# A change to a kernel

A Trainium2 kernel in raw Bass. Each change is traced through the code before it is run; then its result is given, and at the end why.

## The inputs

From the reference program:

~~~python
kernel_name = 'mk_adj_resnorm_d2_adj_r2_8bcbf5'
~~~

The reference program's inputs, by name, type and shape:

~~~text
x: float32 [512, 128]
adj: int32 [512, 512]
L0_gnn_edge_table: float32 [262144, 128]
L0_gnn_w_ih: float32 [384, 128]
L0_gnn_w_hh: float32 [384, 128]
L0_gnn_b_ih: float32 [384]
L0_gnn_b_hh: float32 [384]
L1_gnn_W: float32 [4, 128, 32]
L1_gnn_a: float32 [4, 64, 1]
~~~

## The kernel

This version passes the check below. Parts that the changes do not touch are left out, as marked.

~~~python
from contextlib import ExitStack
import concourse.bass as bass
from concourse import mybir
F32 = mybir.dt.float32
F16 = mybir.dt.float16
BF16 = mybir.dt.bfloat16
U32 = mybir.dt.uint32
I32 = mybir.dt.int32
ALU = mybir.AluOpType
ACT = mybir.ActivationFunctionType
P = 128
EPS = 1e-5
# ... lines 13 to 16 left out
def build_gnn(nc, x, adj, edge_table, w_ih, w_hh, b_ih, b_hh, w_gat, a_gat, out):
    N, H = x.shape
    Q = N // P
    NH, _, D = w_gat.shape
    G = 4
# ... lines 22 to 27 stand in the diff
    NGROUP = N // G
    assert H == P and NH * D == H and Q == 4
    with ExitStack() as ctx:
        def sb(name, shape, dt=F32):
            return ctx.enter_context(nc.sbuf_tensor(name, shape, dt))
        def ps(name, shape, dt=F32):
            return ctx.enter_context(nc.psum_tensor(name, shape, dt))
        def sem(name):
            return ctx.enter_context(nc.semaphore(name))
        x_sb = sb("x_sb", [P, Q, H])
        x_il = sb("x_il", [P, Q, H])
        adj_i = sb("adj_i", [P, Q, N], I32)
# ... lines 40 to 60 stand in the diff
        vals = sparse_area[:, 0:NC * (H + NH)].rearrange("p (c f) -> p c f", c=NC)
        zmax_f = sparse_area[0:NH, NC * (H + NH):NC * (H + NH) + S]
        zmax = sparse_area[0:NH, NC * (H + NH) + S:NC * (H + NH) + 2 * S]
# ... lines 64 to 66 left out
        iota_s = sb("iota_s", [P, S], F16)
        node_id = sb("node_id", [P, Q])
        slot_half = sb("slot_half", [P, NC])
# ... lines 70 to 76 stand in the diff
        xres = y
        ones_adj = sb("ones_adj", [P, N], F16)
        prefix = sb("prefix", [P, Q, N], F16)
# ... lines 80 to 91 left out
        colhot = sb("colhot", [P, Q, S], F16)
        rowhotT = sb("rowhotT", [P, NC, N])
        sgn = sb("sgn", [P, 2, N], F16)
        cnt = sb("cnt", [P, NC])
        row1 = sb("row1", [P, NC])
        row0 = sb("row0", [P, NC])
# ... lines 98 to 103 stand in the diff
        jrow = sb("jrow", [P, S], F16)
        rrow = sb("rrow", [NH, S + 2])
        newrow = sb("newrow", [NH, S + 1])
        edge = sb("edge", [P, NC, H])
        xg = sb("xg", [P, NC, H])
        eprod = sb("eprod", [P, NC, H])
# ... lines 110 to 115 left out
        z_sb = sb("z_sb", [P, NC, NH])
        z2 = sb("z2", [P, NC, NH])
        p_edge = sb("p_edge", [P, NC, NH])
        dinv = sb("dinv", [P, Q, NH])
        g_r = sb("g_r", [P, Q, H])
# ... lines 121 to 126 stand in the diff
        mhalf = sb("mhalf", [P, Q])
        rstd = sb("rstd", [P, Q])
# ... lines 129 to 135 stand in the diff
        m1 = sb("m1", [P, NH])
        nmax = sb("nmax", [P, NH])
        e_sb = T_buf[:].rearrange("p b g f -> p (b g f)")[:, NH * N:2 * NH * N].rearrange("p (n j) -> p n j", n=NH)
        p_sb = prod[:].rearrange("p b g f -> p (b g f)")[:, 0:NH * N].rearrange("p (n j) -> p n j", n=NH)
# ... lines 140 to 146 stand in the diff
        ps_t = [ps(f"ps_t{k}", [P, 4, P]) for k in range(2)]
# ... lines 148 to 162 stand in the diff
        s_const = sem("s_const"); s_biasrow = sem("s_biasrow"); s_abd = sem("s_abd")
        s_wide = sem("s_wide"); s_wa = sem("s_wa"); s_wacp = sem("s_wacp")
        s_adjf = sem("s_adjf"); s_neg = sem("s_neg")
        s_tp = sem("s_tp"); s_tc = sem("s_tc")
        s_prod = sem("s_prod"); s_acol = sem("s_acol"); s_agg = sem("s_agg"); s_aggc = sem("s_aggc")
        s_gate = sem("s_gate"); s_rz = sem("s_rz"); s_dv = sem("s_dv"); s_nn = sem("s_nn"); s_npre = sem("s_npre")
# ... lines 169 to 175 stand in the diff
        s_rr = sem("s_rr"); s_rrc = sem("s_rrc"); s_xg = sem("s_xg"); s_xgc = sem("s_xgc")
        s_edge = [sem(f"s_edge{c}") for c in range(NC)]
        s_ep = sem("s_ep"); s_rT = sem("s_rT"); s_aggs = sem("s_aggs"); s_aggT = sem("s_aggT")
        s_emp = sem("s_emp"); s_er = sem("s_er"); s_erc = sem("s_erc"); s_new = sem("s_new")
        s_uv3 = sem("s_uv3"); s_z = sem("s_z"); s_zs = sem("s_zs"); s_zT = sem("s_zT"); s_zm = sem("s_zm"); s_mT = sem("s_mT")
        s_hg = sem("s_hg"); s_mean = sem("s_mean"); s_meanc = sem("s_meanc"); s_ze = sem("s_ze"); s_pe = sem("s_pe")
        s_vals = sem("s_vals"); s_num = sem("s_num"); s_ds = sem("s_ds"); s_dd = sem("s_dd"); s_pl = sem("s_pl")
        s_o = sem("s_o"); s_out = sem("s_out")
        x_v = x.rearrange("(p q) h -> p q h", q=Q)
# ... lines 185 to 188 left out
        def batch(b):
            return slice(b * BS, (b + 1) * BS)
        @block.sync
# ... lines 192 to 199 stand in the diff
                for b in range(NBUF):
                    sp.dma_start(T_buf[:, b], T_v[b * G:(b + 1) * G].rearrange("i p f -> p i f")).then_inc(s_T[b], 16)
                with sp.Fori(0, NGROUP // NBUF - 1) as it:
                    for b in range(NBUF):
                        sp.wait_ge(s_prod, it * NBUF + b + 1)
                        src = T_v[bass.ds((it * NBUF + b + NBUF) * G, G)].rearrange("i p f -> p i f")
                        sp.dma_start(T_buf[:, b], src).then_inc(s_T[b], 16)
            sp.wait_ge(s_o, 1)
            sp.dma_start(out_v, out_sb[:]).then_inc(s_out, 16)
            sp.wait_ge(s_out, 16)
        @block.gpsimd
        def _(pool):
            nc.gpsimd.memset(ident[:], 0.0).then_inc(s_const, 1)
            nc.gpsimd.memset(headmask[:], 1.0).then_inc(s_const, 1)
            nc.gpsimd.memset(upper16[:], 0.0).then_inc(s_const, 1)
            nc.gpsimd.iota(iota_s[:], [[1, S]], base=0, channel_multiplier=0,
                           allow_small_or_imprecise_dtypes=True).then_inc(s_iota, 1)
            nc.gpsimd.iota(node_id[:], [[1, Q]], base=0, channel_multiplier=Q,
                           allow_small_or_imprecise_dtypes=True).then_inc(s_iota, 1)
            nc.gpsimd.iota(slot_id[:], [[P, NC]], base=0, channel_multiplier=1,
                           allow_small_or_imprecise_dtypes=True).then_inc(s_iota, 1)
            pool.wait_ge(s_const, 3)
            nc.gpsimd.affine_select(out=ident[:], in_=ident[:], compare_op=ALU.not_equal, fill=1.0, base=0,
                                    pattern=[[-1, P]], channel_multiplier=1).then_inc(s_const, 1)
            nc.gpsimd.affine_select(out=headmask[:], in_=headmask[:], compare_op=ALU.is_ge, fill=0.0, base=0,
                                    pattern=[[-D, NH]], channel_multiplier=1).then_inc(s_const, 1)
            nc.gpsimd.affine_select(out=upper16[:], in_=upper16[:], compare_op=ALU.is_ge, fill=1.0, base=0,
                                    pattern=[[-1, P]], channel_multiplier=1).then_inc(s_const, 1)
            pool.wait_ge(s_const, 6)
            nc.gpsimd.affine_select(out=headmask[:], in_=headmask[:], compare_op=ALU.is_ge, fill=0.0, base=D - 1,
                                    pattern=[[D, NH]], channel_multiplier=-1).then_inc(s_const, 1)
            pool.wait_ge(s_xi, 16)
            nc.gpsimd.tensor_copy(x3[:, 0], x_il[:]).then_inc(s_x3, 1)
            pool.wait_ge(s_x3, 1)
            nc.gpsimd.tensor_tensor(xres[:], x_il[:], x3[:, 0], ALU.subtract).then_inc(s_x3, 1)
            pool.wait_ge(s_x3, 2)
            nc.gpsimd.tensor_copy(x3[:, 1], xres[:]).then_inc(s_x3, 1)
            pool.wait_ge(s_x3, 3)
            nc.gpsimd.tensor_tensor(x3[:, 2], xres[:], x3[:, 1], ALU.subtract).then_inc(s_x3, 1)
            for b in range(NB):
                pool.wait_ge(s_idx, b + 1)
                for c in range(b * B, (b + 1) * B):
# ... lines 242 to 251 stand in the diff
                pool.wait_ge(s_adjT, Q)
                with pool.Fori(0, NGROUP // 2) as it:
                    for par in range(2):
                        pool.wait_ge(s_agg, it * 2)
                        src = adjT[:].rearrange("p j (q i) -> p j q i", q=Q)[:, :, :, bass.ds(it * 2 + par, 1)]
                        nc.gpsimd.tensor_copy(acol[:, par].unsqueeze(3), src).then_inc(s_acol, 1)
            for k in range(2):
                pool.wait_ge(s_var, k + 1)
# ... lines 260 to 285 stand in the diff
            def count(b):
                for c in range(b * B, (b + 1) * B):
                    act.wait_ge(s_sel, c + 1)
                    nc.scalar.activation(sgn[:, c % 2, 0:N - 1], sel_bank[c % 2][:, 0:N - 1], ACT.Sign, scale=-1.0,
                                         bias=slot_half[:, c:c + 1], accum_out=cnt[:, c:c + 1])
                    nc.scalar.copy(row1[:, c:c + 1], sel_bank[c % 2][:, N - 1:N]).then_inc(s_cnt, 1)
# ... lines 292 to 312 stand in the diff
            nc.scalar.copy(aggT[:].rearrange("h t p -> h (t p)"), agg_bank).then_inc(s_aggT, 1)
            sparse = act.value_load(flag[0:1, 0:1], min_val=0, max_val=1)
            with act.If(sparse == 0):
                for j in range(Q):
                    act.wait_ge(s_adjTp, j + 1)
                    nc.scalar.copy(adjT[:, j], ps_t[j % 2][:].rearrange("p q i -> p (q i)")).then_inc(s_adjT, 1)
                with act.Fori(0, NGROUP // 2) as it:
                    for par in range(2):
                        act.wait_ge(s_agg, it * 2 + par + 1)
                        dst = aggT[:].rearrange("h t p -> h (t p)")[:, bass.ds((it * 2 + par) * G, G)]
                        nc.scalar.copy(dst, ps_ab[par][:, 0:G]).then_inc(s_aggc, 1)
            act.wait_ge(s_gate, 1)
            nc.scalar.activation(g_r[:], ps_gate[0][:], ACT.Tanh, scale=0.5).then_inc(s_rz, 1)
            nc.scalar.activation(g_z[:], ps_gate[1][:], ACT.Tanh, scale=0.5).then_inc(s_rz, 1)
            act.wait_ge(s_npre, 1)
# ... lines 328 to 385 stand in the diff
                for c in range(b * B, (b + 1) * B):
                    if c >= 2:
                        pe.wait_ge(s_cnt, c - 1)
                    for q in range(Q):
                        mm = nc.tensor.matmul(sel_bank[c % 2], rowhot[:, q, c * P:(c + 1) * P], pos[:, q],
                                              start=(q == 0), stop=(q == Q - 1))
# ... lines 392 to 420 stand in the diff
            def aggregate(b):
                for c in range(b * B, (b + 1) * B):
                    pe.wait_ge(s_rT, c + 1)
                    pe.wait_ge(s_ep, c + 1)
                    mm = nc.tensor.matmul(agg_bank, eprod[:, c], rowhotT[:, c], start=(c == 0), stop=(c == NC - 1))
# ... lines 426 to 453 stand in the diff
                pe.wait_ge(s_aggT, 1)
                for j in range(Q):
                    if j >= 2:
                        pe.wait_ge(s_adjT, j - 1)
# ... lines 458 to 460 left out
                    mm.then_inc(s_adjTp, 1)
# ... lines 462 to 473 left out
            for k in range(3):
                for q in range(Q):
                    mm = nc.tensor.matmul(ps_gate[k][:, q], aggT[:, q], wT[:, k], start=False, stop=(q == Q - 1))
            mm.then_inc(s_gate, 1)
            pe.wait_ge(s_x1, 1)
            for q in range(Q):
                mm = nc.tensor.transpose(ps_t[0][:, q], x1[:, q], ident[:])
# ... lines 481 to 491 stand in the diff
                for n in range(NH):
# ... lines 493 to 499 stand in the diff
                        if n >= 2:
                            pe.wait_ge(s_ptc, t * NH + n - 1)
                        for j in range(Q):
                            mm = nc.tensor.transpose(ps_t[n % 2][:, j], p_sb[:, n, j * P:(j + 1) * P], ident[:])
# ... lines 504 to 509 left out
            with pe.Else():
                pe.wait_ge(s_uv3, 1)
                for b in range(NB):
                    for c in range(b * B, (b + 1) * B):
# ... lines 514 to 517 left out
                                             start=(q == 0), stop=False)
                        for q in range(Q):
                            mm = nc.tensor.matmul(at, colhot[:, q, c * P:(c + 1) * P],
# ... lines 521 to 530 stand in the diff
                        mm = nc.tensor.transpose(zT_bank[b][0:NH, (c - b * B) * P:(c - b * B + 1) * P], z2[:, c], ident[:])
                    mm.then_inc(s_zT, 1)
# ... lines 533 to 550 stand in the diff
                    pe.wait_ge(s_vals, c // B + 1)
                    for q in range(Q):
                        nc.tensor.matmul(num_bank[q // 2][:, q % 2], rowhotT[:, c].rearrange("s (p q) -> s q p", q=Q)[:, q],
# ... lines 554 to 559 left out
        def _(dve):
            chain = [0]
            def link(ins):
                chain[0] += 1
                ins.then_inc(s_dv, 1)
                dve.wait_ge(s_dv, chain[0])
            nc.vector.memset(ones_adj[:], 1.0).then_inc(s_c16, 1)
            nc.vector.memset(ones16[:], 1.0).then_inc(s_c16, 1)
            nc.vector.memset(ones_f[:], 1.0).then_inc(s_c16, 1)
# ... lines 569 to 573 left out
            nc.vector.memset(rrow[:, 0:1], -1.0)
            nc.vector.memset(rrow[:, S + 1:S + 2], -1.0)
            dve.wait_ge(s_bias, 32)
            for k in range(2):
                nc.vector.tensor_tensor(bias_row[:, k], bias_in[:, 0, k:k + 1].broadcast_to([1, Q, H]),
# ... lines 579 to 591 stand in the diff
                t = nc.vector.tensor_tensor_scan(prefix[:, q], ones_adj[:], adj_i[:, q], 0.0, ALU.mult, ALU.add)
            link(t)
            link(nc.vector.tensor_copy(deg16, prefix[:, :, N - 1]))
            nc.vector.tensor_reduce(sums[:, 1:2], deg16, AX, ALU.add).then_inc(s_sum, 1)
# ... lines 596 to 598 left out
            nc.vector.tensor_copy(base[:], ps_b[:, 0:Q]).then_inc(s_basec, 1)
            dve.wait_ge(s_basec, 1)
            def row_onehot(b):
                for q in range(Q):
                    nc.vector.tensor_scalar(is_ge[:, q], iota_s[:, batch(b)], base[:, q:q + 1], None, ALU.is_ge)
                    t = nc.vector.tensor_scalar(is_lt[:, q], iota_s[:, batch(b)], cum[:, q:q + 1], None, ALU.is_lt)
# ... lines 605 to 610 stand in the diff
            nc.vector.tensor_scalar(pos[:, :, N - 1], node_id[:], 1.0, None, ALU.add).then_inc(s_pos, 1)
            def edge_index(b):
                cs = slice(b * B, (b + 1) * B)
                dve.wait_ge(s_cnt, (b + 1) * B)
                link(nc.vector.tensor_scalar(rowoff[:, cs], row1[:, cs], float(N), (N - 1) / 2 - N, ALU.mult, ALU.add))
# ... lines 616 to 621 stand in the diff
                link(nc.vector.tensor_scalar(row0[:, cs], row1[:, cs], -1.0, None, ALU.add))
            def col_onehot(b):
                dve.wait_ge(s_jrc, b + 1)
                for q in range(Q):
                    t = nc.vector.tensor_scalar(colhot[:, q, batch(b)], jrow[:, batch(b)], node_id[:, q:q + 1], None,
                                                ALU.is_equal)
                t.then_inc(s_col, 1)
            def row_onehot_T(b):
                for c in range(b * B, (b + 1) * B):
# ... lines 631 to 668 stand in the diff
                dve.wait_ge(s_xi, 16)
                with dve.Fori(0, NGROUP // NBUF) as it:
                    for b in range(NBUF):
                        dve.wait_ge(s_T[b], it * 16 + 16)
                        dve.wait_ge(s_agg, it * NBUF)
                        xb = x_il[:].rearrange("p q h -> p (q h)").unsqueeze(1).broadcast_to([P, G, Q * H])
                        nc.vector.tensor_tensor(prod[:, b % 2], T_buf[:, b], xb, ALU.mult).then_inc(s_prod, 1)
            dve.wait_ge(s_rz, 1)
# ... lines 677 to 687 stand in the diff
                link(t)
                for q in range(Q):
                    t = nc.vector.bn_aggr(mv[:, q], st6[:, q])
                link(t)
                nc.vector.tensor_scalar(epsv[:], mv[:, :, 1], EPS, None, ALU.add).then_inc(s_var, 1)
                dve.wait_ge(s_rstd, k)
                for q in range(Q):
                    t = nc.vector.tensor_scalar(dst[:, q], src[:, q], mv[:, q, 0:1], rstd[:, q:q + 1],
                                                ALU.subtract, ALU.mult)
# ... lines 697 to 703 stand in the diff
                with dve.Fori(0, Q) as t:
                    at = [0]
                    per = 5 + NH
# ... lines 707 to 711 left out
                    for n in range(NH):
                        ins = nc.vector.tensor_tensor(vm[:, n], ps_v[n][:].rearrange("p q h -> p (q h)"),
# ... lines 714 to 724 left out
                    for n in range(NH):
                        dve.wait_ge(s_pt, t * NH + n + 1)
                        nc.vector.tensor_copy(pT[:, n], ps_t[n % 2][:]).then_inc(s_ptc, 1)
                    dve.wait_ge(s_p, t * NH + NH)
                    nc.vector.reciprocal(rinv[:], rsum[:]).then_inc(s_ri, 1)
                    dve.wait_ge(s_ri, t + 1)
# ... lines 731 to 734 left out
            with dve.Else():
# ... lines 736 to 738 left out
                    ins.then_inc(s_ds, 1)
                    dve.wait_ge(s_ds, steps[0])
                slink(nc.vector.tensor_copy(uv3[:, :, :, 0], u_sb[:]))
# ... lines 742 to 747 stand in the diff
                nc.vector.scalar_tensor_tensor(z2[:], z_sb[:], SLOPE, z_sb[:], ALU.mult, ALU.max).then_inc(s_zs, 1)
                for b in range(NB):
                    dve.wait_ge(s_zT, b + 1)
                    first = 0.0 if b == 0 else zmax_f[:, b * BS - 1:b * BS]
                    slink(nc.vector.tensor_tensor_scan(zmax_f[:, batch(b)], newrow[:, batch(b)], zT_bank[b][0:NH, 0:BS],
                                                       first, ALU.add, ALU.max))
                nc.vector.tensor_tensor_scan(zmax[:, ::-1], newrow[:, S:0:-1], zmax_f[:, ::-1],
                                             0.0, ALU.add, ALU.max).then_inc(s_zm, 1)
                dve.wait_ge(s_mT, 1)
                nc.vector.tensor_tensor(z_sb[:], z2[:], z_bank[:, 0:NC * NH].rearrange("p (c n) -> p c n", c=NC),
                                        ALU.subtract).then_inc(s_ze, 1)
                dve.wait_ge(s_pe, 1)
                for b in range(NB):
                    cs = slice(b * B, (b + 1) * B)
# ... lines 762 to 797 left out
~~~

## The check

Each version is built for the chip and then run in the instruction-level simulator with its race detector on. The run must end, and the outputs must be finite and agree with the reference within bounds. A version can fail by a data race, a semaphore race, a deadlock, NaN or inf, wrong values, a read of memory that it has not written, or a refusal by the build. The simulator fills memory that was never written with NaN and refuses most reads of bytes that still belong to an earlier tile. The race detector takes semaphore waits and drains, with what follows from them, as order. Queue order serves between TensorE's matmuls and transposes, except in the row-tile case below; on another engine it does not order a compute instruction's write after an earlier compute instruction's read, whatever the distance. It also counts as data races, when nothing orders them, two engines on one PSUM bank and 32-partition quadrant, reads included; two matmuls from different row tiles of one tiling mode into one bank and quadrant; and two Pool instructions in which different Q7 cores both read or both write the same 16 partitions, the cores being counted from each operand's start partition. A wait on an engine's compute instruction covers its earlier compute instructions. Most reads of SBUF or PSUM bytes last written under another tensor's name are refused, padding included.

## Change 1, to the kernel above

~~~diff
--- before.py
+++ after.py
@@ -22,6 +22,7 @@
     NBUF = 2
     NC = 9
     B = 3
+    BPE = 1
     NB = NC // B
     S = NC * P
     BS = B * P
@@ -40,21 +41,21 @@
         wih_sb = sb("wih_sb", [P, 3, H])
         whh_sb = sb("whh_sb", [P, 3, H])
         bias_in = sb("bias_in", [1, 2, 3, H])
-        wg_sb = sb("wg_sb", [P, NH, D])
+        wcat = sb("wcat", [P, H + 2 * NH])
         a_col = sb("a_col", [P, 2])
         ident = sb("ident", [P, P])
         ones_row = sb("ones_row", [1, P])
         bias_row = sb("bias_row", [1, 4, Q, H])
         headmask = sb("headmask", [P, NH])
-        colhot32 = sb("colhot32", [P, Q, S])
-        dense_area = colhot32[:].rearrange("p q s -> p (q s)")
-        adj_f = dense_area[:, 0:Q * N].rearrange("p (q j) -> p q j", q=Q)
-        negm = dense_area[:, Q * N:2 * Q * N].rearrange("p (q j) -> p q j", q=Q)
+        adj_f_all = sb("adj_f", [P, Q, N])
+        adj_f = adj_f_all[:]
+        negm_all = sb("negm", [P, Q, N])
+        negm = negm_all[:]
         adjT = sb("adjT", [P, Q, N])
         xT = sb("xT", [P, Q, P])
         wT = sb("wT", [P, 7, P])
         a_bd = sb("a_bd", [P, 2, NH])
-        wa = sb("wa", [P, 2 * NH])
+        wa = wcat[:, H:H + 2 * NH]
         wa_wide = sb("wa_wide", [P, NH, P])
         T_buf = sb("T_buf", [P, NBUF, G, Q * H])
         sparse_area = T_buf[:].rearrange("p b g f -> p (b g f)")
@@ -70,7 +71,7 @@
         upper16 = sb("upper16", [P, P], F16)
         ones16 = sb("ones16", [P, P], F16)
         ident16 = sb("ident16", [P, P], F16)
-        mean_col = sb("mean_col", [P, 1])
+        mean_col = sb("mean_col", [P, 1], BF16)
         ones_f = sb("ones_f", [P, P])
         x3 = sb("x3", [P, 3, Q, H], BF16)
         y = sb("y", [P, Q, H])
@@ -98,6 +99,8 @@
         slot_id = sb("slot_id", [P, NC])
         rowoff = sb("rowoff", [P, NC])
         eidx_f = sb("eidx_f", [P, NC])
+        sidx_f = sb("sidx_f", [P, NC])
+        sidx = sb("sidx", [P, NC], U32)
         eidx = sb("eidx", [P, NC], U32)
         jcast = sb("jcast", [P, NC, P], F16)
         rcast = sb("rcast", [P, NC, NH], F16)
@@ -121,6 +124,7 @@
         g_z = sb("g_z", [P, Q, H])
         g_n = sb("g_n", [P, Q, H])
         g_t = sb("g_t", [P, Q, H])
+        g_t2 = sb("g_t2", [P, Q, H])
         st6 = sb("st6", [P, Q, 6])
         mv = sb("mv", [P, Q, 2])
         epsv = sb("epsv", [P, Q])
@@ -129,7 +133,9 @@
         x1 = sb("x1", [P, Q, H])
         x1T = sb("x1T", [P, Q, P])
         x1T_il = x1T[:].rearrange("h t p -> h (t p)").rearrange("h (s q) -> h q s", q=Q)
-        h_sb = sb("h_sb", [P, Q, H])
+        h3 = sb("h3", [P, 3, Q, H], BF16)
+        hres = y
+        h_sb = g_t
         u_sb = sb("u_sb", [P, Q, 2 * NH])
         vm = T_buf[:].rearrange("p b g f -> p (b g f)")[:, 0:NH * N].rearrange("p (n j) -> p n j", n=NH)
         vmax = sb("vmax", [P, NH])
@@ -140,7 +146,7 @@
         rsum = sb("rsum", [P, NH])
         rinv = sb("rinv", [P, NH])
         pT = prod[:].rearrange("p b g f -> p (b g f)")[:, NH * N:2 * NH * N].rearrange("p (n q i) -> p n q i", n=NH, q=Q)
-        hp = sb("hp", [P, Q, H])
+        hp = g_t2
         out_sb = g_n
         ps_gate = [ps(f"ps_gate{k}", [P, Q, H]) for k in range(4)]
         ps_v = ps_gate
@@ -148,15 +154,19 @@
         ps_a = ps("ps_a", [P, Q, P])
         ps_b = ps("ps_b", [P, 512])
         sel_bank = [ps_t[k][:].rearrange("p q i -> p (q i)") for k in range(2)]
-        xg_bank = [ps_a[:].rearrange("p q i -> p (q i)"), ps_gate[3][:].rearrange("p q h -> p (q h)")]
+        xg_bank = ps_a[:].rearrange("p q i -> p (q i)")
+        rrow_bank = sel_bank
+        proj_bank = [t.rearrange("p q f -> p (q f)")[:, 0:2 * (H + 2 * NH)].rearrange("p (q f) -> p q f", q=2)
+                     for t in (ps_a[:], ps_gate[1][:])]
         agg_bank = ps_b[:]
         z_bank = ps_gate[0][:].rearrange("p q h -> p (q h)")
         zT_bank = [ps_t[0][:].rearrange("p q i -> p (q i)"), ps_t[1][:].rearrange("p q i -> p (q i)"),
+                   ps_b[:]]
+        hg_bank = [ps_gate[2][:].rearrange("p q h -> p (q h)"), ps_gate[3][:].rearrange("p q h -> p (q h)"),
                    ps_gate[1][:].rearrange("p q h -> p (q h)")]
-        hg_bank = [ps_gate[2][:].rearrange("p q h -> p (q h)"), ps_gate[3][:].rearrange("p q h -> p (q h)"), ps_b[:]]
         num_bank = [ps_t[k][:].rearrange("p q i -> p (q i)")[:, 0:2 * (H + NH)].rearrange("p (q f) -> p q f", q=2)
                     for k in range(2)]
-        row_bank = ps_gate[2][:].rearrange("p q h -> p (q h)")
+        row_bank = ps_gate[3][:].rearrange("p q h -> p (q h)")
         ps_ab = [ps_a[:].rearrange("p q i -> p (q i)"), ps_b[:]]
         s_x = sem("s_x"); s_xi = sem("s_xi"); s_adj = [sem(f"s_adj{q}") for q in range(Q)]; s_w = sem("s_w"); s_bias = sem("s_bias"); s_ac = sem("s_ac")
         s_T = [sem(f"s_T{b}") for b in range(NBUF)]
@@ -169,7 +179,7 @@
         s_var = sem("s_var"); s_rstd = sem("s_rstd"); s_x1 = sem("s_x1")
         s_h = sem("s_h"); s_hc = sem("s_hc"); s_v = sem("s_v")
         s_e = sem("s_e"); s_p = sem("s_p"); s_pt = sem("s_pt"); s_ptc = sem("s_ptc"); s_att = sem("s_att")
-        s_slot = sem("s_slot"); s_hnc = sem("s_hnc"); s_basec = sem("s_basec"); s_adjTp = sem("s_adjTp"); s_adjT = sem("s_adjT"); s_x1T = sem("s_x1T"); s_uc = sem("s_uc"); s_ri = sem("s_ri"); s_iota = sem("s_iota"); s_c16 = sem("s_c16"); s_x3 = sem("s_x3"); s_scan = sem("s_scan"); s_sq = sem("s_sq")
+        s_slot = sem("s_slot"); s_whh = sem("s_whh"); s_sidx = sem("s_sidx"); s_xs = [sem(f"s_xs{c}") for c in range(NC)]; s_h3 = sem("s_h3"); s_hres = sem("s_hres"); s_hnc = sem("s_hnc"); s_basec = sem("s_basec"); s_adjTp = sem("s_adjTp"); s_adjT = sem("s_adjT"); s_x1T = sem("s_x1T"); s_uc = sem("s_uc"); s_ri = sem("s_ri"); s_iota = sem("s_iota"); s_c16 = sem("s_c16"); s_x3 = sem("s_x3"); s_scan = sem("s_scan"); s_sq = sem("s_sq")
         s_sum = sem("s_sum"); s_base = sem("s_base"); s_tot = sem("s_tot"); s_flag = sem("s_flag"); s_pos = sem("s_pos")
         s_hn = sem("s_hn"); s_row = sem("s_row"); s_sel = sem("s_sel"); s_cnt = sem("s_cnt"); s_idx = sem("s_idx")
         s_cast = sem("s_cast"); s_jr = sem("s_jr"); s_jrc = sem("s_jrc"); s_col = sem("s_col"); s_c32 = sem("s_c32")
@@ -192,8 +202,9 @@
         def _(sp):
             for q in range(Q):
                 sp.dma_start(adj_i[:, q], adj_v[:, q]).then_inc(s_adj[q], 16)
+            sp.dma_start(whh_sb[:], w_hh.rearrange("(g p) h -> p g h", p=P)).then_inc(s_whh, 16)
             sp.dma_start(wih_sb[:], w_ih.rearrange("(g p) h -> p g h", p=P)).then_inc(s_w, 16)
-            sp.dma_start(whh_sb[:], w_hh.rearrange("(g p) h -> p g h", p=P)).then_inc(s_w, 16)
+            sp.dma_start(x_il[:], x_v).then_inc(s_xi, 16)
             sp.wait_ge(s_flag, 1)
             sparse = sp.value_load(flag[0:1, 0:1], min_val=0, max_val=1)
             with sp.If(sparse == 0):
@@ -242,10 +253,12 @@
                     nc.gpsimd.indirect_dma_start(
                         out=edge[:, c], out_offset=None, in_=edge_table,
                         in_offset=bass.IndirectOffsetOnAxis(ap=eidx[:, c:c + 1], axis=0)).then_inc(s_edge[c], 16)
-            pool.wait_ge(s_col, NB)
-            for q in range(Q):
-                t = nc.gpsimd.tensor_copy(colhot32[:, q], colhot[:, q])
-            t.then_inc(s_c32, 1)
+                if b >= BPE:
+                    pool.wait_ge(s_sidx, b - BPE + 1)
+                    for c in range(b * B, (b + 1) * B):
+                        nc.gpsimd.indirect_dma_start(
+                            out=xg[:, c], out_offset=None, in_=x,
+                            in_offset=bass.IndirectOffsetOnAxis(ap=sidx[:, c:c + 1], axis=0)).then_inc(s_xs[c], 16)
             pool.wait_ge(s_flag, 1)
             sparse = pool.value_load(flag[0:1, 0:1], min_val=0, max_val=1)
             with pool.If(sparse == 0):
@@ -260,26 +273,24 @@
                 nc.gpsimd.tensor_tensor(rstd[:], epsv[:], mhalf[:], ALU.pow).then_inc(s_rstd, 1)
         @block.scalar
         def _(act):
-            act.dma_start(x_sb[:], x.rearrange("(t p) h -> p t h", p=P)).then_inc(s_x, 16)
-            act.dma_start(x_il[:], x_v).then_inc(s_xi, 16)
-            act.dma_start(wg_sb[:], w_gat.rearrange("n p d -> p n d")).then_inc(s_w, 16)
             act.dma_start(bias_in[:, 0], b_ih.rearrange("(a g h) -> a g h", a=1, g=3)).then_inc(s_bias, 16)
             act.dma_start(bias_in[:, 1], b_hh.rearrange("(a g h) -> a g h", a=1, g=3)).then_inc(s_bias, 16)
+            act.dma_start(x_sb[:], x.rearrange("(t p) h -> p t h", p=P)).then_inc(s_x, 16)
+            act.dma_start(wcat[:, 0:H].rearrange("p (n d) -> p n d", n=NH), w_gat.rearrange("n p d -> p n d"))\
+                .then_inc(s_w, 16)
             with nc.allow_non_contiguous_dma(reason="256 attention weights"):
                 for n in range(NH):
                     act.dma_start(a_col[n * D:(n + 1) * D, :],
                                   a_gat[n, :, 0].rearrange("(k d) -> d k", k=2)).then_inc(s_ac, 16)
             act.wait_ge(s_tp, 1)
             nc.scalar.copy(xT[:], ps_t[0][:]).then_inc(s_tc, 1)
-            act.wait_ge(s_tp, 2)
-            nc.scalar.copy(wT[:, 0:4], ps_t[1][:]).then_inc(s_tc, 1)
-            act.wait_ge(s_tp, 3)
-            nc.scalar.copy(wT[:, 4:7], ps_t[0][:, 0:3]).then_inc(s_tc, 1)
-            act.wait_ge(s_wa, 1)
-            nc.scalar.copy(wa[:], ps_b[:, 0:2 * NH]).then_inc(s_wacp, 1)
             for q in range(Q):
                 act.wait_ge(s_adj[q], 16)
             nc.scalar.activation(rowhotT[:, 0:Q], adj_i[:], ACT.Square, accum_out=sums[:, 0:1]).then_inc(s_sq, 1)
+            act.wait_ge(s_tp, 2)
+            nc.scalar.copy(wT[:, 4:7], ps_t[1][:, 0:3]).then_inc(s_tc, 1)
+            act.wait_ge(s_tp, 3)
+            nc.scalar.copy(wT[:, 0:4], ps_a[:]).then_inc(s_tc, 1)
             act.wait_ge(s_hn, 1)
             nc.scalar.copy(hn_sb[:], ps_gate[3][:]).then_inc(s_hnc, 1)
             act.wait_ge(s_slot, 1)
@@ -292,21 +303,23 @@
             def keep_jrow(b):
                 act.wait_ge(s_jr, b + 1)
                 nc.scalar.copy(jrow[:, batch(b)], row_bank[:, 0:BS]).then_inc(s_jrc, 1)
-            def keep_xg_rrow(b):
+            def keep_xg(b):
                 act.wait_ge(s_xg, b + 1)
-                nc.scalar.copy(xg[:, b * B:(b + 1) * B].rearrange("p c h -> p (c h)"), xg_bank[b % 2][:, 0:BS])\
+                nc.scalar.copy(xg[:, b * B:(b + 1) * B].rearrange("p c h -> p (c h)"), xg_bank[:, 0:BS])\
                     .then_inc(s_xgc, 1)
-                act.wait_ge(s_rr, b + 1)
-                nc.scalar.copy(rrow[:, 1 + b * BS:1 + (b + 1) * BS], row_bank[0:NH, 0:BS]).then_inc(s_rrc, 1)
             count(0)
+            act.wait_ge(s_wa, 1)
+            nc.scalar.copy(wa, ps_b[:, 0:2 * NH]).then_inc(s_wacp, 1)
             count(1)
             keep_jrow(0)
             count(2)
-            keep_xg_rrow(0)
+            for b in range(BPE):
+                keep_xg(b)
             keep_jrow(1)
-            keep_xg_rrow(1)
             keep_jrow(2)
-            keep_xg_rrow(2)
+            for b in range(NB):
+                act.wait_ge(s_rr, b + 1)
+                nc.scalar.copy(rrow[:, 1 + b * BS:1 + (b + 1) * BS], rrow_bank[b % 2][0:NH, 0:BS]).then_inc(s_rrc, 1)
             act.wait_ge(s_er, 1)
             nc.scalar.copy(erow[:].rearrange("a q p -> a (q p)"), row_bank[0:1, :]).then_inc(s_erc, 1)
             act.wait_ge(s_aggs, 1)
@@ -328,58 +341,63 @@
             nc.scalar.activation(g_n[:], g_n[:], ACT.Tanh).then_inc(s_nn, 1)
             act.wait_ge(s_h, 1)
             nc.scalar.copy(x1T[:], ps_t[0][:]).then_inc(s_x1T, 1)
-            act.wait_ge(s_h, 3)
-            nc.scalar.copy(h_sb[:], ps_a[:]).then_inc(s_hc, 1)
+            act.wait_ge(s_uc, 1)
             with act.If(sparse == 0):
+                for k in range(2):
+                    t = nc.scalar.copy(h_sb[:, 2 * k:2 * k + 2], proj_bank[k][:, :, 0:H])
+                t.then_inc(s_hc, 1)
                 with act.Fori(0, Q) as t:
                     for n in range(NH):
                         act.wait_ge(s_e, t * NH + n + 1)
                         nc.scalar.activation(p_sb[:, n], e_sb[:, n], ACT.Exp, bias=nmax[:, n:n + 1],
                                              accum_out=rsum[:, n:n + 1]).then_inc(s_p, 1)
             with act.Else():
+                for k in range(2):
+                    t = nc.scalar.copy(h3[:, 0, 2 * k:2 * k + 2], proj_bank[k][:, :, 0:H])
+                t.then_inc(s_h3, 1)
+                act.wait_ge(s_hres, 1)
+                nc.scalar.copy(h3[:, 1], hres[:]).then_inc(s_h3, 1)
                 act.wait_ge(s_mean, 1)
                 nc.scalar.copy(meanrow[:, 0:H], ps_a[0:1, 0].rearrange("a i -> a i")).then_inc(s_meanc, 1)
                 act.wait_ge(s_ze, 1)
                 nc.scalar.activation(p_edge[:], z_sb[:], ACT.Exp).then_inc(s_pe, 1)
         @block.tensor
         def _(pe):
+            pe.wait_ge(s_biasrow, 1)
+            for k in range(4):
+                nc.tensor.matmul(ps_gate[k][:], ones_row[:], bias_row[:, k].rearrange("a q h -> a (q h)"),
+                                 start=True, stop=False)
             pe.wait_ge(s_const, 4)
             pe.wait_ge(s_x, 16)
             for q in range(Q):
                 mm = nc.tensor.transpose(ps_t[0][:, q], x_sb[:, q], ident[:])
             mm.then_inc(s_tp, 1)
-            pe.wait_ge(s_w, 48)
-            for g in range(3):
-                nc.tensor.transpose(ps_t[1][:, g], wih_sb[:, g], ident[:])
-            nc.tensor.transpose(ps_t[1][:, 3], wg_sb[:].rearrange("p n d -> p (n d)"), ident[:]).then_inc(s_tp, 1)
-            pe.wait_ge(s_tc, 1)
-            for g in range(3):
-                mm = nc.tensor.transpose(ps_t[0][:, g], whh_sb[:, g], ident[:])
-            mm.then_inc(s_tp, 1)
-            pe.wait_ge(s_tc, 3)
-            pe.wait_ge(s_abd, 1)
-            nc.tensor.matmul(ps_b[:, 0:2 * NH], wT[:, 3], a_bd[:].rearrange("p k n -> p (k n)"),
-                             start=True, stop=True).then_inc(s_wa, 1)
-            def bias(k):
-                nc.tensor.matmul(ps_gate[k][:], ones_row[:], bias_row[:, k].rearrange("a q h -> a (q h)"),
-                                 start=True, stop=False)
-            pe.wait_ge(s_biasrow, 1)
-            for k, g in ((3, 2), (0, 0), (1, 1)):
-                bias(k)
-                for q in range(Q):
-                    mm = nc.tensor.matmul(ps_gate[k][:, q], xT[:, q], wT[:, 4 + g], start=False,
-                                          stop=(k == 3 and q == Q - 1))
-                if k == 3:
-                    mm.then_inc(s_hn, 1)
-            pe.wait_ge(s_wacp, 1)
+            pe.wait_ge(s_const, 6)
+            pe.wait_ge(s_c16, 3)
             pe.wait_ge(s_sum, 1)
             for n in range(Q):
                 mm = nc.tensor.matmul(ps_b[:, 0:Q], upper16[:] if n == 0 else ones16[:], deg_pad[:, Q - n:2 * Q - n],
                                       start=(n == 0), stop=(n == Q - 1))
             mm.then_inc(s_base, 1)
+            pe.wait_ge(s_whh, 16)
+            for g in range(3):
+                mm = nc.tensor.transpose(ps_t[1][:, g], whh_sb[:, g], ident[:])
+            mm.then_inc(s_tp, 1)
+            pe.wait_ge(s_w, 32)
+            for g in range(3):
+                nc.tensor.transpose(ps_a[:, g], wih_sb[:, g], ident[:])
+            nc.tensor.transpose(ps_a[:, 3], wcat[:, 0:H], ident[:]).then_inc(s_tp, 1)
             pe.wait_ge(s_sq, 1)
             pe.wait_ge(s_basec, 1)
             nc.tensor.matmul(ps_b[:, 0:2], ones_f[:], sums[:], start=True, stop=True).then_inc(s_tot, 1)
+            def hidden(k, g):
+                for q in range(Q):
+                    mm = nc.tensor.matmul(ps_gate[k][:, q], xT[:, q], wT[:, 4 + g], start=False,
+                                          stop=(k == 3 and q == Q - 1))
+                return mm
+            pe.wait_ge(s_tc, 2)
+            hidden(3, 2).then_inc(s_hn, 1)
+            hidden(0, 0)
             def select(b):
                 pe.wait_ge(s_row, b + 1)
                 pe.wait_ge(s_pos, 1)
@@ -392,29 +410,30 @@
                     mm.then_inc(s_sel, 1)
             def source_row(b):
                 pe.wait_ge(s_cast, b + 1)
-                if b >= 1:
-                    pe.wait_ge(s_rrc, b)
+                if b == 0:
+                    pe.wait_ge(s_hnc, 1)
+                else:
+                    pe.wait_ge(s_jrc, b)
                 for c in range(b * B, (b + 1) * B):
                     mm = nc.tensor.matmul(row_bank[:, (c - b * B) * P:(c - b * B + 1) * P], jcast[:, c], ident16[:],
                                           start=True, stop=True)
                 mm.then_inc(s_jr, 1)
             def target_row(b):
-                pe.wait_ge(s_jrc, b + 1)
+                if b >= 2:
+                    pe.wait_ge(s_rrc, b - 1)
                 for c in range(b * B, (b + 1) * B):
-                    mm = nc.tensor.matmul(row_bank[0:NH, (c - b * B) * P:(c - b * B + 1) * P], rcast[:, c], ident16[:],
-                                          start=True, stop=True)
+                    mm = nc.tensor.matmul(rrow_bank[b % 2][0:NH, (c - b * B) * P:(c - b * B + 1) * P], rcast[:, c],
+                                          ident16[:], start=True, stop=True)
                 mm.then_inc(s_rr, 1)
             def source_features(b):
                 pe.wait_ge(s_col, b + 1)
-                if b == 0:
-                    pe.wait_ge(s_x3, 4)
-                    pe.wait_ge(s_hnc, 1)
-                if b >= 2:
-                    pe.wait_ge(s_xgc, b - 1)
+                pe.wait_ge(s_x3, 4)
+                if b >= 1:
+                    pe.wait_ge(s_xgc, b)
                 for c in range(b * B, (b + 1) * B):
                     for q in range(Q):
                         for k in range(3):
-                            mm = nc.tensor.matmul(xg_bank[b % 2][:, (c - b * B) * P:(c - b * B + 1) * P],
+                            mm = nc.tensor.matmul(xg_bank[:, (c - b * B) * P:(c - b * B + 1) * P],
                                                   colhot[:, q, c * P:(c + 1) * P], x3[:, k, q],
                                                   start=(q == 0 and k == 0), stop=(q == Q - 1 and k == 2))
                 mm.then_inc(s_xg, 1)
@@ -426,28 +445,31 @@
                 if b == NB - 1:
                     mm.then_inc(s_aggs, 1)
             select(0)
+            hidden(1, 1)
+            pe.wait_ge(s_tc, 3)
+            pe.wait_ge(s_abd, 1)
+            pe.wait_ge(s_flag, 1)
+            nc.tensor.matmul(ps_b[:, 0:2 * NH], wT[:, 3], a_bd[:].rearrange("p k n -> p (k n)"),
+                             start=True, stop=True).then_inc(s_wa, 1)
             select(1)
             source_row(0)
             select(2)
-            source_features(0)
-            target_row(0)
+            pe.wait_ge(s_wacp, 1)
+            for b in range(BPE):
+                source_features(b)
             source_row(1)
-            pe.wait_ge(s_flag, 1)
+            source_row(2)
+            pe.wait_ge(s_cnt, NC)
+            for b in range(NB):
+                target_row(b)
             aggregate(0)
-            source_features(1)
-            target_row(1)
-            source_row(2)
             aggregate(1)
-            source_features(2)
-            target_row(2)
-            pe.wait_ge(s_rrc, NB)
+            pe.wait_ge(s_jrc, NB)
             pe.wait_ge(s_emp, 1)
             for q in range(Q):
                 mm = nc.tensor.transpose(row_bank[0:1, q * P:(q + 1) * P], empty[:, q:q + 1], ident[:])
             mm.then_inc(s_er, 1)
             aggregate(2)
-            pe.wait_ge(s_erc, 1)
-            bias(2)
             sparse = pe.value_load(flag[0:1, 0:1], min_val=0, max_val=1)
             with pe.If(sparse == 0):
                 pe.wait_ge(s_adjf, 1)
@@ -481,11 +503,7 @@
             mm.then_inc(s_h, 1)
             pe.wait_ge(s_x1T, 1)
             for q in range(Q):
-                mm = nc.tensor.matmul(ps_b[:, q * 2 * NH:(q + 1) * 2 * NH], x1T_il[:, q], wa[:], start=True, stop=True)
-            mm.then_inc(s_h, 1)
-            for q in range(Q):
-                mm = nc.tensor.matmul(ps_a[:, q], x1T_il[:, q], wg_sb[:].rearrange("p n d -> p (n d)"),
-                                      start=True, stop=True)
+                mm = nc.tensor.matmul(proj_bank[q // 2][:, q % 2], x1T_il[:, q], wcat[:], start=True, stop=True)
             mm.then_inc(s_h, 1)
             with pe.If(sparse == 0):
                 pe.wait_ge(s_wide, 1)
@@ -493,7 +511,6 @@
                     mm = nc.tensor.matmul(ps_v[n][:], wa_wide[:, n], x1T_il, start=True, stop=True)
                 mm.then_inc(s_v, 1)
                 pe.wait_ge(s_hc, 1)
-                pe.wait_ge(s_uc, 1)
                 with pe.Fori(0, Q) as t:
                     for n in range(NH):
                         pe.wait_ge(s_p, t * NH + n + 1)
@@ -521,10 +538,6 @@
                                                   uv3[:, q, 0:NH].rearrange("p n k -> p (n k)"),
                                                   start=False, stop=(q == Q - 1))
                 mm.then_inc(s_z, 1)
-                pe.wait_ge(s_hc, 1)
-                for q in range(Q):
-                    mm = nc.tensor.matmul(ps_a[0:1, 0], mean_col[:], h_sb[:, q], start=(q == 0), stop=(q == Q - 1))
-                mm.then_inc(s_mean, 1)
                 pe.wait_ge(s_zs, 1)
                 for b in range(NB):
                     for c in range(b * B, (b + 1) * B):
@@ -533,18 +546,23 @@
                 def gather_h(b):
                     for c in range(b * B, (b + 1) * B):
                         for q in range(Q):
-                            mm = nc.tensor.matmul(hg_bank[b][:, (c - b * B) * P:(c - b * B + 1) * P],
-                                                  colhot32[:, q, c * P:(c + 1) * P], h_sb[:, q],
-                                                  start=(q == 0), stop=(q == Q - 1))
+                            for k in range(3):
+                                mm = nc.tensor.matmul(hg_bank[b][:, (c - b * B) * P:(c - b * B + 1) * P],
+                                                      colhot[:, q, c * P:(c + 1) * P], h3[:, k, q],
+                                                      start=(q == 0 and k == 0), stop=(q == Q - 1 and k == 2))
                     mm.then_inc(s_hg, 1)
-                pe.wait_ge(s_c32, 1)
-                pe.wait_ge(s_uc, 1)
+                pe.wait_ge(s_h3, 3)
                 gather_h(0)
-                gather_h(1)
+                for k in range(3):
+                    for q in range(Q):
+                        mm = nc.tensor.matmul(ps_a[0:1, 0], mean_col[:], h3[:, k, q], start=(k == 0 and q == 0),
+                                              stop=(k == 2 and q == Q - 1))
+                mm.then_inc(s_mean, 1)
                 pe.wait_ge(s_zm, 1)
                 for c in range(NC):
                     mm = nc.tensor.transpose(z_bank[:, c * NH:(c + 1) * NH], zmax[:, c * P:(c + 1) * P], ident[0:NH, 0:NH])
                 mm.then_inc(s_mT, 1)
+                gather_h(1)
                 gather_h(2)
                 pe.wait_ge(s_meanc, 1)
                 for c in range(NC):
@@ -579,13 +597,6 @@
                                         bias_in[:, 1, k:k + 1].broadcast_to([1, Q, H]), ALU.add)
             nc.vector.tensor_copy(bias_row[:, 2], bias_in[:, 0, 2:3].broadcast_to([1, Q, H]))
             nc.vector.tensor_copy(bias_row[:, 3], bias_in[:, 1, 2:3].broadcast_to([1, Q, H])).then_inc(s_biasrow, 1)
-            dve.wait_ge(s_const, 7)
-            nc.vector.tensor_copy(ident16[:], ident[:])
-            dve.wait_ge(s_iota, 3)
-            nc.vector.tensor_scalar(slot_half[:], slot_id[:], 0.5, None, ALU.add).then_inc(s_slot, 1)
-            dve.wait_ge(s_ac, 16 * NH)
-            nc.vector.tensor_scalar(a_bd[:, 0], headmask[:], a_col[:, 0:1], None, ALU.mult)
-            nc.vector.tensor_scalar(a_bd[:, 1], headmask[:], a_col[:, 1:2], None, ALU.mult).then_inc(s_abd, 1)
             dve.wait_ge(s_c16, 1)
             for q in range(Q):
                 dve.wait_ge(s_adj[q], 16)
@@ -605,6 +616,13 @@
                 link(t)
                 nc.vector.tensor_tensor(rowhot[:, :, batch(b)], is_ge[:], is_lt[:], ALU.mult).then_inc(s_row, 1)
             row_onehot(0)
+            dve.wait_ge(s_const, 7)
+            nc.vector.tensor_copy(ident16[:], ident[:])
+            dve.wait_ge(s_iota, 3)
+            nc.vector.tensor_scalar(slot_half[:], slot_id[:], 0.5, None, ALU.add).then_inc(s_slot, 1)
+            dve.wait_ge(s_ac, 16 * NH)
+            nc.vector.tensor_scalar(a_bd[:, 0], headmask[:], a_col[:, 0:1], None, ALU.mult)
+            nc.vector.tensor_scalar(a_bd[:, 1], headmask[:], a_col[:, 1:2], None, ALU.mult).then_inc(s_abd, 1)
             for q in range(Q):
                 t = nc.vector.tensor_scalar(pos[:, q], prefix[:, q], base[:, q:q + 1], POS_MAX, ALU.add, ALU.min)
             link(t)
@@ -616,6 +634,10 @@
                 link(nc.vector.scalar_tensor_tensor(eidx_f[:, cs], cnt[:, cs], 0.5, rowoff[:, cs], ALU.mult, ALU.add))
                 nc.vector.tensor_scalar(eidx[:, cs], eidx_f[:, cs], 0.0, float(N * N - 1), ALU.max, ALU.min)\
                     .then_inc(s_idx, 1)
+                if b >= BPE:
+                    link(nc.vector.tensor_scalar(sidx_f[:, cs], cnt[:, cs], 0.5, (N - 1) / 2, ALU.mult, ALU.add))
+                    nc.vector.tensor_scalar(sidx[:, cs], sidx_f[:, cs], 0.0, float(N - 1), ALU.max, ALU.min)\
+                        .then_inc(s_sidx, 1)
                 nc.vector.tensor_scalar(jcast[:, cs], cnt[:, cs].unsqueeze(2).broadcast_to([P, B, P]),
                                         0.5, (N - 1) / 2, ALU.mult, ALU.add)
                 nc.vector.tensor_copy(rcast[:, cs], row1[:, cs].unsqueeze(2).broadcast_to([P, B, NH])).then_inc(s_cast, 1)
@@ -631,38 +653,40 @@
                     nc.vector.tensor_scalar(rowhotT[:, c], iota_s[:, 0:N], row0[:, c:c + 1], None, ALU.is_equal)\
                         .then_inc(s_rT, 1)
             def products(b):
-                dve.wait_ge(s_xgc, b + 1)
+                if b < BPE:
+                    dve.wait_ge(s_xgc, b + 1)
                 for c in range(b * B, (b + 1) * B):
                     dve.wait_ge(s_edge[c], 16)
+                    if b >= BPE:
+                        dve.wait_ge(s_xs[c], 16)
                     nc.vector.tensor_tensor(eprod[:, c], edge[:, c], xg[:, c], ALU.mult).then_inc(s_ep, 1)
             row_onehot(1)
-            edge_index(0)
-            row_onehot(2)
-            edge_index(1)
-            col_onehot(0)
             dve.wait_ge(s_tot, 1)
             link(nc.vector.tensor_copy(totals[:], ps_b[:, 0:2]))
             link(nc.vector.tensor_tensor(same[:], totals[:, 0:1], totals[:, 1:2], ALU.is_equal))
             nc.vector.scalar_tensor_tensor(flag[:], totals[:, 1:2], float(S), same[:], ALU.is_le, ALU.mult)\
                 .then_inc(s_flag, 1)
+            edge_index(0)
+            row_onehot(2)
+            edge_index(1)
+            col_onehot(0)
             edge_index(2)
             row_onehot_T(0)
-            col_onehot(1)
             products(0)
             row_onehot_T(1)
-            col_onehot(2)
             products(1)
             row_onehot_T(2)
+            col_onehot(1)
+            col_onehot(2)
             products(2)
             dve.wait_ge(s_rrc, NB)
             link(nc.vector.tensor_tensor(newrow[:], rrow[:, 1:S + 2], rrow[:, 0:S + 1], ALU.not_equal))
             nc.vector.tensor_scalar(newrow[:], newrow[:], NEG, None, ALU.mult).then_inc(s_new, 1)
             sparse = dve.value_load(flag[0:1, 0:1], min_val=0, max_val=1)
             with dve.If(sparse == 0):
-                dve.wait_ge(s_c32, 1)
                 nc.vector.tensor_copy(adj_f, adj_i[:]).then_inc(s_adjf, 1)
                 dve.wait_ge(s_wacp, 1)
-                nc.vector.tensor_copy(wa_wide[:], wa[:, 0:NH].unsqueeze(2).broadcast_to([P, NH, P])).then_inc(s_wide, 1)
+                nc.vector.tensor_copy(wa_wide[:], wcat[:, H:H + NH].unsqueeze(2).broadcast_to([P, NH, P])).then_inc(s_wide, 1)
                 nc.vector.tensor_scalar(negm.rearrange("p q (j s) -> p q j s", j=Q),
                                         adj_i[:].rearrange("p q (s j) -> p q j s", j=Q), 0.0, NEG, ALU.is_le, ALU.mult)\
                     .then_inc(s_neg, 1)
@@ -677,11 +701,12 @@
             link(nc.vector.scalar_tensor_tensor(g_t[:], g_r[:], 1.0, hn_sb[:], ALU.add, ALU.mult))
             nc.vector.scalar_tensor_tensor(g_n[:], g_t[:], 0.5, ps_gate[2][:], ALU.mult, ALU.add).then_inc(s_npre, 1)
             dve.wait_ge(s_rz, 2)
+            nc.vector.tensor_scalar(g_t2[:], g_z[:], -0.5, 0.5, ALU.mult, ALU.add)
+            link(nc.vector.tensor_scalar(g_z[:], g_z[:], 0.5, 1.5, ALU.mult, ALU.add))
+            nc.vector.tensor_tensor(g_z[:], g_z[:], x_sb[:], ALU.mult)
             dve.wait_ge(s_nn, 1)
-            link(nc.vector.tensor_tensor(g_t[:], x_sb[:], g_n[:], ALU.subtract))
-            nc.vector.tensor_tensor(y[:], x_sb[:], g_n[:], ALU.add)
-            link(nc.vector.scalar_tensor_tensor(g_t[:], g_z[:], 1.0, g_t[:], ALU.add, ALU.mult))
-            link(nc.vector.scalar_tensor_tensor(y[:], g_t[:], 0.5, y[:], ALU.mult, ALU.add))
+            link(nc.vector.tensor_tensor(y[:], g_n[:], g_t2[:], ALU.mult))
+            link(nc.vector.tensor_tensor(y[:], y[:], g_z[:], ALU.add))
             def layernorm(src, dst, done, k):
                 for q in range(Q):
                     t = nc.vector.bn_stats(st6[:, q], src[:, q])
@@ -697,7 +722,9 @@
                 t.then_inc(done, 1)
             layernorm(y, x1, s_x1, 1)
             dve.wait_ge(s_h, 2)
-            nc.vector.tensor_copy(u_sb[:], ps_b[:, 0:Q * 2 * NH].rearrange("p (q n) -> p q n", q=Q)).then_inc(s_uc, 1)
+            for k in range(2):
+                t = nc.vector.tensor_copy(u_sb[:, 2 * k:2 * k + 2], proj_bank[k][:, :, H:H + 2 * NH])
+            t.then_inc(s_uc, 1)
             dve.wait_ge(s_uc, 1)
             with dve.If(sparse == 0):
                 dve.wait_ge(s_v, 1)
@@ -742,6 +769,13 @@
                 slink(nc.vector.tensor_tensor(uvres[:], u_sb[:], uv3[:, :, :, 0], ALU.subtract))
                 slink(nc.vector.tensor_copy(uv3[:, :, :, 1], uvres[:]))
                 nc.vector.tensor_tensor(uv3[:, :, :, 2], uvres[:], uv3[:, :, :, 1], ALU.subtract).then_inc(s_uv3, 1)
+                dve.wait_ge(s_h3, 1)
+                for k in range(2):
+                    t = nc.vector.tensor_tensor(hres[:, 2 * k:2 * k + 2], proj_bank[k][:, :, 0:H],
+                                                h3[:, 0, 2 * k:2 * k + 2], ALU.subtract)
+                t.then_inc(s_hres, 1)
+                dve.wait_ge(s_h3, 2)
+                nc.vector.tensor_tensor(h3[:, 2], hres[:], h3[:, 1], ALU.subtract).then_inc(s_h3, 1)
                 dve.wait_ge(s_z, 1)
                 slink(nc.vector.tensor_reduce(z_sb[:], z_bank[:, 0:NC * 3 * NH].rearrange("p (c n k) -> p c n k", c=NC, n=NH),
                                               AX, ALU.add))
~~~

### Trace

1. The diff in order.
- Constants: `BPE = 1`.
- SBUF: `wcat` replaces `wg_sb` and holds `wa`; `colhot32` goes; `adj_f` and `negm` become tensors; `mean_col` is BF16; new `sidx_f`, `sidx`, `g_t2`, `h3`; aliases `hres = y`, `h_sb = g_t`, `hp = g_t2`.
- PSUM: single `xg_bank` (ps_a); `rrow_bank` (ps_t); `proj_bank` (ps_a, ps_gate[1]); `row_bank` moves to ps_gate[3]; `zT_bank[2]` to ps_b, `hg_bank[2]` to ps_gate[1].
- Semaphores: `s_whh`, `s_sidx`, `s_xs[c]`, `s_h3`, `s_hres`.
- SP and Activation: loads reordered. Pool: gathers of `xg` for batches 1 and 2; the `colhot32` copies go.
- Activation: copies reordered; `h3` planes; wait `s_uc`.
- TensorE: biases first, `hidden`, one projection, three-plane `gather_h` and mean.
- VectorE: constants and flag moved; `sidx`; new gate arithmetic; `u_sb` from two banks; `hres`.

2. SBUF space. `colhot32` gave back 4·1152·4 = 18432 bytes per partition. `adj_f` and `negm` take 16384, `h3` 3072, `g_t2` 2048; `h_sb` and `hp` return 4096. Net growth is negative apart from small columns, so no space question remains.

3. Early TensorE order: is there a cycle? Biases wait `s_biasrow`, which needs only DMAs. The base matmul waits `s_sum`, from scans that need `s_adj`, `s_bias` and `s_c16`, none of them from TensorE. `s_tot` needs `s_sq`, which Activation reaches after `s_tp` 1, already issued. `hidden(3, 2)` waits `s_tc` 2; Activation's second copy needs `s_tp` 2, issued earlier. `select(0)` needs `s_row` 1 and `s_pos`, both after `s_basec`. The `wa` matmul needs `s_flag`, set after `row_onehot(1)` and `s_tot`, before `edge_index(0)`. No loop.

4. Middle trips. Activation: count(0), wa, count(1), jrow 0, count(2), xg 0, jrow 1, jrow 2, three rrow. TensorE: select(1), source_row(0), select(2), source_features(0), source_row(1), source_row(2), target rows. `source_row(0)` needs `s_cast` 1 from `edge_index(0)`, which needs `s_cnt` 3. `source_row(2)` waits `s_jrc` 2, supplied by `keep_jrow(1)`. `target_row(2)` waits `s_rrc` 1. VectorE's `products(1)` waits `s_xs[3..5]`, whose gathers wait `s_sidx` 1 on Pool from `edge_index(1)`. `col_onehot(1)` comes later and needs `s_jrc` 2. Every count arrives.

5. PSUM reuse. ps_b passes base, totals, wa, aggregate: `s_basec`, `s_flag` and `s_wacp` separate them. ps_a passes wih transposes to xg: `source_features(0)` follows `s_wacp`, after the third Activation copy. ps_gate[3] becomes `row_bank` after `s_hnc`. `rrow_bank` is written after `s_cnt` 9, so both sel banks are read out. ps_gate[1] is written by the projection after `s_x1`, which follows `s_rz` 2. Closed.

6. Does the bias placed early in ps_gate[2] survive? `row_bank` left that bank and `hg_bank[0]` is written only after the gates, so nothing with `start=True` hits it between. The Trainium skill's PSUM page says a first matmul clears bits over its bank, and no other lands there.

7. Projection consumers. `s_h` is now 1 for the transposes and 2 for the projection. VectorE waits 2, copies both banks, increments `s_uc`; Activation waits `s_uc` before reading the same banks; VectorE's `hres` waits `s_h3` 1. Two engines never overlap on a bank there. `gather_h` and the mean wait `s_h3` 3, so hg_bank[2] and ps_a are free. The width is 2·(128 + 2·NH), within 512 for NH up to 4. `h3` is BF16 like `colhot` is 16-bit; `mean_col` is BF16 as well.

8. `hres = y`: does VectorE overwrite `y` under its own layernorm reads? `layernorm(y, x1, s_x1, 1)` increments `s_x1`, TensorE waits it, and VectorE waits `s_h` 2 before `hres`. That wait chain covers the reads.

9. The gate arithmetic:
`nc.vector.tensor_scalar(g_t2[:], g_z[:], -0.5, 0.5, ALU.mult, ALU.add)`
`link(nc.vector.tensor_scalar(g_z[:], g_z[:], 0.5, 1.5, ALU.mult, ALU.add))`
`nc.vector.tensor_tensor(g_z[:], g_z[:], x_sb[:], ALU.mult)`
Algebra: z = (1 + g_z)/2, so 1 − z = 0.5 − 0.5·g_z and the x factor is 1 + z = 1.5 + 0.5·g_z. The old form is x + n + z·(x − n), which equals that. Values are right.

10. Order in step 9: is the first read of `g_z` finished when the second instruction writes `g_z`? The first instruction carries no increment and no wait follows it. `link` places `ins.then_inc(s_dv, 1)` and then `dve.wait_ge` after the second instruction, so the wait stands behind the write. The only earlier wait is `s_rz` 2, before both. The read of bytes [P, Q, H] of `g_z` and the overwrite of the same bytes are two VectorE instructions joined by queue order alone. The check does not accept queue order on VectorE for a write after a read. The offending read is the neighbour's. The branch is not conditional, so it happens on every run.

11. The rest of the block. The third instruction reads `g_z` after the link, ordered. `g_t2` is covered by the same link before `y` reads it. `link(y = g_n * g_t2)` covers the `g_z` product before the sum reads it. The removed code had a `link` before rewriting `g_t`, so no such pair stood there.

12. Other repeated writes: `is_ge` of `row_onehot(1)` is rewritten after the `pos` link, which covers the read by `rowhot`; `row_onehot(2)` follows links of `edge_index(0)`. Closed.

13. Weighing: deadlock, space, PSUM sharing and values close on printed lines. The unordered `g_z` read and overwrite on VectorE is certain on every schedule and would be reported by the detector as a data race before any output is compared. Lines 762 to 797 are not printed, but they come after it. The forecast is a data race.

Verdict before the run: it fails with a data race (chance of passing: 6 in 100).

### Result

The version passed the check.

## Why change 1 passed

A near version deadlocked:

~~~text
DeadlockException: Deadlock detected!
simulate(): machine quiescent with 42 timeline(s) still parked — deadlock:
  core 0 I-107: parked on SemWait { wait: SyncWait { sync_type: semaphore, id: 219, ant_name: Some("s_o"), wait_mode: sem_ge_imm, wait_value: Some(1), wait_reg: None }, receive_overhead_ns: 0 }
  core 0 I-1107: parked on SemWait { wait: SyncWait { sync_type: semaphore, id: 175, ant_name: Some("s_cnt"), wait_mode: sem_ge_imm, wait_value: Some(3), wait_reg: None }, receive_overhead_ns: 7 }
  core 0 I-137: parked on SemWait { wait: SyncWait { sync_type: semaphore, id: 176, ant_name: Some("s_idx"), wait_mode: sem_ge_imm, wait_value: Some(1), wait_reg: None }, receive_overhead_ns: 8 }
[cut]
~~~

From that version to this one:

~~~diff
--- before.py
+++ after.py
@@ -294,6 +294,4 @@
             act.wait_ge(s_hn, 1)
             nc.scalar.copy(hn_sb[:], ps_gate[3][:]).then_inc(s_hnc, 1)
-            act.wait_ge(s_wa, 1)
-            nc.scalar.copy(wa, ps_b[:, 0:2 * NH]).then_inc(s_wacp, 1)
             act.wait_ge(s_slot, 1)
             def count(b):
@@ -311,4 +309,6 @@
                     .then_inc(s_xgc, 1)
             count(0)
+            act.wait_ge(s_wa, 1)
+            nc.scalar.copy(wa, ps_b[:, 0:2 * NH]).then_inc(s_wacp, 1)
             count(1)
             keep_jrow(0)
~~~

The place easiest to break is Activation's copy of `wa`, now inside the selection work. TensorE issues `select(0)` before the `wa` matmul. In that batch, chunk c = 2 meets `if c >= 2:` and `pe.wait_ge(s_cnt, c - 1)`, so it needs `s_cnt` 1, which only Activation's `count(0)` gives.

The near version put `act.wait_ge(s_wa, 1)` ahead of `count(0)`. Activation waited for the matmul, and TensorE, at c = 2, waited for the count. The message fits: I-1107 on `s_cnt` 3 is likely VectorE in `edge_index(0)`, I-137 on `s_idx` 1 likely Pool, I-107 on `s_o` SP's output wait. The two waits that close the cycle are in the cut part or inferred from the code.

Here `count(0)` comes first. It gives `s_cnt` 1 to 3, `select(0)` ends, the matmul runs once `s_flag` is set, and `s_wa` releases the copy. `count(1)` follows; `select(1)` is issued after that matmul. `pe.wait_ge(s_wacp, 1)` stands after `select(2)`, so the copy also precedes `aggregate(0)` on `ps_b`. The code decides this. The pass settles nothing about the chip.

The trace in hindsight. Step 10 went wrong as a forecast. It took `nc.vector.tensor_scalar(g_t2[:], g_z[:], -0.5, 0.5, ALU.mult, ALU.add)`, then the in-place rewrite of `g_z`, as a certain report. No printed wait separates the two, and the check's statement says queue order does not cover a write after a read on this engine, yet the run reported nothing. Statement and result disagree there; no line shown explains why. The Trainium skill warns of a stale same-engine read after a write. Step 13's "certain on every schedule" went beyond the evidence.

Step 3 closed with "No loop" without visiting `pe.wait_ge(s_cnt, c - 1)` inside `select(0)`, the wait on which the near version deadlocked. Step 4 listed the right Activation order, "count(0), wa, count(1)", but never said that this order is what breaks the cycle. Tracing c = 2 would have shown it before the run.

Step 7's "Two engines never overlap on a bank there" leaves out the branch under `with pe.If(sparse == 0):`. There, for NH of 2 or more, the matmul into `ps_v[1]` writes `ps_gate[1]`, which is `proj_bank[1]`, after `pe.wait_ge(s_wide, 1)` alone. VectorE's copy to `u_sb` and Activation's copy to `h_sb` may still have to read that bank, since `pe.wait_ge(s_hc, 1)` stands after these matmuls. The pass does not show that this branch is safe.

To carry over. When a PSUM copy moves among loops that feed another engine, trace each guarded wait inside those loops, here c = 2, to see whether the producer needs work queued behind the moved copy.
